# A change to a kernel

A Trainium2 kernel in raw Bass. Each change is traced through the code before it is run; then its result is given, and at the end why.

## The inputs

From the reference program:

~~~python
kernel_name = 'mk_xattn_ffn_d1_seqx_r4_7d5f06'
~~~

The reference program's inputs, by name, type and shape:

~~~text
x: float32 [32, 256, 256]
ctx_1024: float32 [32, 256, 256]
mask_BxS2_bf0: bool [32, 256]
L0_xattn_Wq: float32 [256, 1024]
L0_xattn_Wk: float32 [256, 1024]
L0_xattn_Wv: float32 [256, 1024]
L0_xattn_Wo: float32 [1024, 256]
L0_xattn_bo: float32 [256]
L0_ffn_router_w: float32 [32, 256]
L0_ffn_router_b: float32 [32]
L0_ffn_weights1: float32 [32, 256, 64]
L0_ffn_bias1: float32 [32, 64]
L0_ffn_weights2: float32 [32, 64, 256]
L0_ffn_bias2: float32 [32, 256]
~~~

## The kernel

This version passes the check below. Parts that the changes do not touch are left out, as marked.

~~~python
import numpy as np
import concourse.bass as bass
import concourse.mybir as mybir
F32 = mybir.dt.float32
F32R = mybir.dt.float32r
BF16 = mybir.dt.bfloat16
I32 = mybir.dt.int32
U32 = mybir.dt.uint32
U8 = mybir.dt.uint8
ALU = mybir.AluOpType
ACT = mybir.ActivationFunctionType
AX = mybir.AxisListType
B, N, D, H, DH = 32, 256, 256, 16, 64
INNER = H * DH
E, FH = 32, 64
PAIRS = H // 2
STEPS = B * PAIRS
TOK = B * N
PAGES = (TOK - (E - 1) + 127) // 128 + (E - 1)
ROW = 260
C_MEAN, C_RSTD, C_ID, C_EXP = 256, 257, 258, 259
GRP = 5
NRT, NFW, NFX, NFO = 4, 12, 4, 8
NFH = 3
NGRP = PAGES // GRP
WCOL = 128 + 256 + 1
FLT_MAX = float(np.finfo(np.float32).max)
EPS = 1e-5
ITEMS = [("xT", 0), ("v", 2), ("cT", 0), ("v", 3), ("x2T", 0), ("lg", 0), ("v", 0), ("v", 1)]
AHEAD = 3
SLOTS = 4
NXR = 3
FIRST, LAST = -13, STEPS + 20
def items_of(i):
    row, k = i // PAIRS, i % PAIRS
    out = []
    if 0 <= i + AHEAD < STEPS:
        out.append(("qk", (i + AHEAD) // PAIRS, (i + AHEAD) % PAIRS))
    kind, idx = ITEMS[k]
    out.append((kind, row - 2 if kind in ("x2T", "lg") else row if kind == "v" and idx >= 2 else row + 1, idx))
    return [it for it in out if 0 <= it[1] < B]
def attention_ffn_kernel(nc, x, ctx, mask, wq, wk, wv, wo, bo, rwt, rb, fw, out):
    from contextlib import ExitStack
# ... lines 44 to 46 left out
    order = [it for i in range(FIRST, LAST) for it in items_of(i)]
    seq = {it: n for n, it in enumerate(order)}
    with ExitStack() as c:
        def sb(name, shape, dt=F32):
            return c.enter_context(nc.sbuf_tensor(name, shape, dt))
        def sem(name):
            return c.enter_context(nc.semaphore(name))
        pages = nc.dram_tensor("pages", [PAGES * 128, ROW], F32, kind="Internal").ap()
        pages_g = pages.rearrange("(g p) c -> p g c", p=128)
        W = {n: (sb(n + "h", [128, 2, INNER], F32R), sb(n + "l", [128, 2, INNER], F32R)) for n in ("q", "k", "v")}
        WO = (sb("woh", [128, PAIRS, D], F32R), sb("wol", [128, PAIRS, D], F32R))
        RWT = sb("rwt", [128, 2, E])
        RB = sb("rb", [128, 2, E])
        BO = sb("bo", [128, 2, D])
        ident = sb("ident", [128, 128])
        tri = sb("tri", [128, 128], BF16)
        ones = sb("ones", [128, 128], BF16)
        iota = sb("iota", [128, E])
        iota_i = sb("iotai", [128, E], I32)
        mhalf = sb("mhalf", [128, 2])
        onesf = sb("onesf", [128, E])
        pre = sb("pre", [128, ROW])
        X = sb("x", [128, 2, 2, D])
        CT = sb("ct", [128, 2, 2, D])
        XBO = sb("xbo", [128, 2, 2, D])
        XH = sb("xh", [128, 2, D])
        XT = (sb("xth", [128, 2, 2, N], F32R), sb("xtl", [128, 2, 2, N], F32R))
        CTT = (sb("ctth", [128, 2, 2, N], F32R), sb("cttl", [128, 2, 2, N], F32R))
        QK = sb("qk", [128, SLOTS, 4, N], F32R)
        QK2 = sb("qk2", [128, SLOTS, 2, 2, N], F32R)
        V = sb("v", [128, 2, 2, INNER])
        PBT = sb("pbt", [128, 2, 2, 2, 386])
        PB, PT = PBT[:, 0, :, :, :], PBT[:, 1, :, :, :]
        OT = (sb("oth", [128, 2, N], F32R), sb("otl", [128, 2, N], F32R))
        MK = sb("mk", [128, 2, N], U8)
        MF = sb("mf", [128, N])
        MN = sb("mn", [128, N])
        M = sb("m", [128, 2, 384])
        DG = sb("dg", [128, 2, 128])
        dgr = sb("dgr", [128, 1])
        dg4 = sb("dg4", [128, 2, 2])
        st1, mv1, ve1, rs1 = sb("st1", [128, 2, 6]), sb("mv1", [128, 2, 2]), sb("ve1", [128, 2]), sb("rs1", [128, 2])
        st2, ve2 = sb("st2", [128, 2, 6]), sb("ve2", [128, 2])
        nm, sm, rc = (sb(n, [128, 2, 4]) for n in ("nm", "sm", "rc"))
        sd = sb("sd", [128, 2, 2])
        XR = sb("xr", [128, NXR, 2, ROW])
        XX = sb("xx", [128, 2, 2, D])
        XH2, X2T = XX[:, 0, :, :], XX[:, 1, :, :]
        LG = sb("lg", [128, 2, E])
# ... lines 96 to 98 left out
        OH = sb("oh", [128, 2, E], BF16)
        RK = sb("rk", [128, 2, E])
# ... lines 101 to 114 left out
        xx_flat = XX[:, :, :, :].rearrange("p a t d -> p (a t d)")
        def parts(a, n, count, at=0):
            return [a[:, at + j * n:at + (j + 1) * n] for j in range(count)]
        RT = [a.rearrange("p (g c) -> p g c", g=GRP) for a in parts(v_flat, GRP * ROW, 3) + parts(pbt_flat, GRP * ROW, 1)]
        FW = parts(pbt_flat, WCOL, 4, GRP * ROW) + parts(ct_flat, WCOL, 2) + parts(xbo_flat, WCOL, 2) + parts(xr_flat, WCOL, 4)
        FX = parts(xx_flat, D, 4)
        FXT, FHT = parts(x_flat, D, 2), parts(x_flat, 128, NFH, 2 * D)
        FO = [MF[:, :], MN[:, :], DG[:, :, :].rearrange("p j n -> p (j n)")] + parts(M[:, :, :].rearrange("p j n -> p (j n)"), D, 3) + parts(XH[:, :, :].rearrange("p t d -> p (t d)"), D, 2)
        PIECES = [("q", 0), ("k", 0), ("v", 0), ("q", 1), ("k", 1), ("v", 1), ("o", 0)]
        STG = [v_flat[:, 0:1024], v_flat[:, 1024:2048], pbt_flat[:, 0:1024], pbt_flat[:, 1024:2048], pbt_flat[:, 2048:3072],
               xx_flat[:, :], v_flat[:, 2048:4096]]
        def piece(k, part):
            n, half = PIECES[k]
            if n == "o":
                return STG[k].rearrange("p (c n) -> p c n", c=PAIRS), WO[part][:, :, :]
            return STG[k].rearrange("p (c n) -> p c n", c=2), W[n][part][:, :, half * 512:half * 512 + 512]
        PS = c.enter_context(nc.psum_tensor("ps", [128, 8, 512], F32))
        B_S, B_PT, B_O, B_WO, B_IT = 0, 2, 4, 5, 6
        RKP = PS[:, B_O, 320:320 + 3 * E]
        l_w = [sem(f"l_w{k}") for k in range(len(PIECES))]
        l_qk = [sem(f"l_qk{j}") for j in range(SLOTS)]
        l_c = [sem(f"l_c{j}") for j in range(5)]
        l_x, l_ct, l_mk = ([sem(f"{n}{j}") for j in range(2)] for n in ("l_x", "l_ct", "l_mk"))
        l_pre = [sem(f"l_pre{j}") for j in range(NGRP)]
        p_s, p_it, p_pt, p_pv, p_wo, p_rk = (sem(n) for n in ("p_s", "p_it", "p_pt", "p_pv", "p_wo", "p_rk"))
        a_w, a_ex, a_pt, a_oh, a_xt, a_ct, a_qk, a_v, a_x2t = (
            sem(n) for n in ("a_w", "a_ex", "a_pt", "a_oh", "a_xt", "a_ct", "a_qk", "a_v", "a_x2t"))
        (v_c, v_w, v_mx, v_rc, v_pn, v_ol, v_xt, v_ct, v_st, v_xh, v_dg, v_x2, v_s2, v_xh2, v_lg, v_oh, v_cn, v_sc, v_ad, v_t, v_ql, v_fx, v_m8, v_mi, v_ex) = (
            sem(n) for n in ("v_c", "v_w", "v_mx", "v_rc", "v_pn", "v_ol", "v_xt", "v_ct", "v_st", "v_xh", "v_dg", "v_x2", "v_s2", "v_xh2",
                             "v_lg", "v_oh", "v_cn", "v_sc", "v_ad", "v_t", "v_ql", "v_fx", "v_m8", "v_mi", "v_ex"))
        g_c, g_rs, g_xb, g_m, g_r2, g_id, g_nd, g_a, g_t = (
            sem(n) for n in ("g_c", "g_rs", "g_xb", "g_m", "g_r2", "g_id", "g_nd", "g_a", "g_t"))
        g_sc = [[sem(f"g_sc{j}{t}") for t in range(2)] for j in range(NXR)]
        f_rt = [sem(f"f_rt{j}") for j in range(NRT)]
        f_w = [sem(f"f_w{j}") for j in range(NFW)]
        f_o = [sem(f"f_o{j}") for j in range(NFO)]
        fv_x, fp_t, fa_t, fp_h, fa_h, fp_y, fv_o, fv_1 = (
            sem(n) for n in ("fv_x", "fp_t", "fa_t", "fp_h", "fa_h", "fp_y", "fv_o", "fv_1"))
        def waiter(eng):
            seen = {}
            def need(s, n):
                if n > seen.get(s.name, 0):
                    seen[s.name] = n
                    eng.wait_ge(s, n)
            return need
        def evacuated(n):
            if n < 0:
                return []
            kind, b, idx = order[n]
            return {"xT": [(a_xt, b + 1), (v_xt, b + 1)], "cT": [(a_ct, b + 1), (v_ct, b + 1)],
                    "qk": [(a_qk, PAIRS * b + idx + 1), (v_ql, PAIRS * b + idx + 1)], "v": [(a_v, 4 * b + idx + 1)],
                    "x2T": [(a_x2t, b + 1)], "lg": [(v_lg, b + 1)]}[kind]
        def bank_of(it):
            return B_IT + seq[it] % 2
        def jobs(i, k):
            b, r = divmod(i - k, PAIRS)
            return b if r == 0 and 0 <= b < B else None
        SPLITS = {-5: (0, 1), -3: (2,), -2: (3, 4), -1: (5, 6)}
        K_ST1, K_RS1, K_XH = -12, -10, -9
        K_LOAD, K_M, K_DG, K_XB = -17, -6, -4, -3
        K_X2, K_RS2, K_XH2, K_LG, K_RK, K_PG, K_SCAN, K_ADDR = 11, 13, 19, 21, 24, 25, 26, 27
        block = c.enter_context(nc.Block())
        @block.sync
        def _(sp):
            need = waiter(sp)
            def load(b):
                j = b % 2
                if b >= 2:
                    need(v_xh, 2 * (b - 1))
                    need(g_xb, b - 1)
                sp.dma_start(X[:, j, :, :], x_v[b]).then_inc(l_x[j], 16)
                if b >= 2:
                    need(p_it, seq[("cT", b - 2, 0)] + 1)
                sp.dma_start(CT[:, j, :, :], c_v[b]).then_inc(l_ct[j], 16)
                if b >= 2:
                    need(g_m, 4 * (b - 1))
                sp.dma_start(MK[:, j, :], mask[b].partition_broadcast(128)).then_inc(l_mk[j], 16)
            def spread(i):
                j = i % SLOTS
                need(v_ql, i + 1)
                need(p_s, 2 * (i - SLOTS + 1))
                for h in range(2):
                    own, other = slice(64 * h, 64 * h + 64), slice(64 - 64 * h, 128 - 64 * h)
                    sp.dma_start(QK2[own, j, h, :, :].bitcast(F32), QK[own, j, 0:2, :].bitcast(F32)).then_inc(l_qk[j], 16)
                    sp.dma_start(QK2[other, j, h, :, :].bitcast(F32), QK[own, j, 0:4:3, :].bitcast(F32)).then_inc(l_qk[j], 16)
            def weights(k):
                n, half = PIECES[k]
                src = {"q": wq, "k": wk, "v": wv, "o": wo}[n].rearrange("(c p) n -> p c n", p=128)
                sp.dma_start(piece(k, 0)[0], src if n == "o" else src[:, :, half * 512:half * 512 + 512]).then_inc(l_w[k], 16)
            load(0)
            for k in range(len(PIECES)):
                weights(k)
            load(1)
            sp.dma_start(BO[:, 0, :], bo.partition_broadcast(128)).then_inc(l_c[0], 16)
            sp.dma_start(BO[:, 1, :], bo.partition_broadcast(128)).then_inc(l_c[1], 16)
            sp.dma_start(RWT[:, :, :], rwt.rearrange("(c p) e -> p c e", p=128)).then_inc(l_c[2], 16)
            sp.dma_start(RB[:, 0, :], rb.partition_broadcast(128)).then_inc(l_c[3], 16)
            sp.dma_start(RB[:, 1, :], rb.partition_broadcast(128)).then_inc(l_c[4], 16)
            need(g_c, 2)
            for i in range(FIRST, LAST):
                if 0 <= i + AHEAD < STEPS:
                    spread(i + AHEAD)
                b = jobs(i, K_LOAD)
                if b is not None and b >= 2:
                    load(b)
                if 0 <= i < NGRP:
                    sp.dma_start(pages_g[:, GRP * i:GRP * i + GRP, :],
                                 pre[:, :].unsqueeze(1).to_broadcast([128, GRP, ROW])).then_inc(l_pre[i], 16)
            for j in range(NXR):
# ... lines 224 to 226 left out
            def rows(g):
                if g >= NRT:
                    j0 = GRP * (g - NRT + 1)
                    need(fv_o, j0)
                    for j in range(max(j0 - NFO, 0), j0):
                        need(f_o[j % NFO], 16 * (j // NFO + 1))
                sp.dma_start(RT[g % NRT], pages_g[:, GRP * g:GRP * g + GRP, :]).then_inc(f_rt[g % NRT], 16)
            rows(0)
            rows(1)
            for j in range(PAGES):
# ... lines 237 to 239 left out
                need(f_rt[g % NRT], 16 * (g // NRT + 1))
                e = sp.value_load(RT[g % NRT][0:1, j % GRP, C_EXP:C_EXP + 1].bitcast(I32), min_val=0, max_val=E - 1)
                need(fp_y, j - NFW + 1)
                need(fa_h, j - NFW + 1)
                sp.dma_start(FW[j % NFW], fw[bass.ds(e, 1), :, :]).then_inc(f_w[j % NFW], 16)
            for j in range(NFO):
                need(f_o[j], 16 * len(range(j, PAGES, NFO)))
        @block.tensor
        def _(pe):
            need = waiter(pe)
            need(g_c, 12)
            def product(dst, stat, mov, first, last):
                (sh, sl), (mh, ml) = stat, mov
                pe.matmul(dst, sh, mh, start=first, stop=False)
                pe.matmul(dst, sh, ml, start=False, stop=False)
                return pe.matmul(dst, sl, mh, start=False, stop=last)
            def item(it):
# ... lines 257 to 262 left out
                if kind in ("xT", "cT"):
# ... lines 264 to 269 left out
                    for ch in range(2):
                        for t in range(2):
                            ins = pe.transpose(bank[:, ch * 256 + t * 128:ch * 256 + t * 128 + 128],
                                               src[:, t, ch * 128:ch * 128 + 128], ident[:, :])
                elif kind == "qk":
                    need(v_w, 2 if idx < 4 else 5)
                    need(v_xt, b + 1)
                    need(v_ct, b + 1)
                    for s, (w, a) in enumerate((("q", XT), ("k", CTT))):
                        for ch in range(2):
                            ins = product(bank[:, s * N:s * N + N],
                                          [t[:, ch, idx * 128:idx * 128 + 128] for t in W[w]],
                                          [t[:, j, ch, :] for t in a], ch == 0, ch == 1)
                elif kind == "v":
# ... lines 284 to 286 left out
                    for ch in range(2):
                        ins = product(bank, [a[:, j, ch, t * 128:t * 128 + 128] for a in CTT],
                                      [w[:, ch, half * 512:half * 512 + 512] for w in W["v"]], ch == 0, ch == 1)
                elif kind == "x2T":
                    need(v_xh2, 2 * (b + 1))
                    for ch in range(2):
                        for t in range(2):
                            ins = pe.transpose(bank[:, ch * 256 + t * 128:ch * 256 + t * 128 + 128],
                                               XH2[:, t, ch * 128:ch * 128 + 128], ident[:, :])
                elif kind == "lg":
                    need(l_c[2], 16)
                    need(a_x2t, b + 1)
                    for t in range(2):
                        for ch in range(2):
                            ins = pe.matmul(bank[:, t * E:t * E + E], X2T[:, ch, t * 128:t * 128 + 128], RWT[:, ch, :],
                                            start=ch == 0, stop=ch == 1)
                ins.then_inc(p_it, 1)
            def scores(i):
                j = i % SLOTS
                need(l_qk[j], 64 * (i // SLOTS + 1))
                need(v_mx, 4 * i)
                for qb in range(2):
                    q, n = slice(qb * 128, qb * 128 + 128), 128 + 128 * qb
                    for h in range(2):
                        pe.matmul(PS[:, B_S + h, qb * 128:qb * 128 + n], QK2[:, j, h, 0, q], QK2[:, j, h, 1, 0:n], start=True, stop=False)
                    for h in range(2):
                        r = slice(64 * h, 64 * h + 64)
                        ins = pe.matmul(PS[:, B_S + h, qb * 128:qb * 128 + n], QK[r, j, 2, q], QK[r, j, 1, 0:n], start=False, stop=True)
                        if qb == 1:
                            ins.then_inc(p_s, 1)
            def transposes(i):
                for h in range(2):
                    need(v_pn, 4 * i + 3 + h)
                    need(a_pt, 2 * (i - 1) + h + 1)
                    for k in range(3):
                        ins = pe.transpose(PS[:, B_PT + h, k * 128 + k // 2:k * 128 + k // 2 + 128],
                                           PB[:, i % 2, h, k * 128:k * 128 + 128], ident[:, :])
                    ins.then_inc(p_pt, 1)
            def ranks_of(b):
                i = min(PAIRS * b + K_RK - 2, STEPS)
                need(v_oh, 2 * (b + 1))
                need(a_oh, i)
                need(v_ol, i)
                pe.matmul(RKP[:, 0:E], tri[:, :], OH[:, 0, :], start=True, stop=True)
                pe.matmul(RKP[:, E:2 * E], tri[:, :], OH[:, 1, :], start=True, stop=False)
                pe.matmul(RKP[:, E:2 * E], ones[:, :], OH[:, 0, :], start=False, stop=True)
                pe.matmul(RKP[:, 2 * E:3 * E], ones[:, :], OH[:, 0, :], start=True, stop=False)
                pe.matmul(RKP[:, 2 * E:3 * E], ones[:, :], OH[:, 1, :], start=False, stop=True).then_inc(p_rk, 1)
            def values(i):
                b, p = divmod(i, PAIRS)
# ... lines 337 to 343 left out
                for k in range(2):
                    for h in range(2):
                        col = (2 * p + h) * 64
                        ins = pe.matmul(PS[64 * h:64 * h + 64, B_O, 128 * k:N + 1], V[:, j, k, col:col + 64],
                                        PT[:, i % 2, h, 257 * k:257 + 129 * k], start=k == 0, stop=k == 1)
                ins.then_inc(p_pv, 1)
            def project(i):
                b, p = divmod(i, PAIRS)
# ... lines 352 to 356 left out
                for t in range(2):
                    (oh, ol), (wh, wl) = [a[:, i % 2, t * 128:t * 128 + 128] for a in OT], [w[:, p, :] for w in WO]
                    dst = PS[:, B_WO, t * D:t * D + D]
                    pe.matmul(dst, oh, wh, start=p == 0 and t == 0, stop=False, skip_group_check=True)
                    pe.matmul(dst, oh, wl, start=False, stop=False, skip_group_check=True)
                    ins = pe.matmul(dst, ol, wh, start=False, stop=p == PAIRS - 1, skip_group_check=True)
                ins.then_inc(p_wo, 1)
            for i in range(FIRST, LAST):
                its = items_of(i)
# ... lines 366 to 380 left out
            def f_transposes(j):
                need(fv_x, j + 1)
                if j < 2:
                    need(v_mx, 4 * STEPS)
                need(fa_t, j - 1)
                for ch in range(2):
                    ins = pe.transpose(PS[:, j % 2, ch * 128:ch * 128 + 128], FX[j % NFX][:, ch * 128:ch * 128 + 128], ident[:, :])
                ins.then_inc(fp_t, 1)
            def f_hidden(j):
                need(fa_t, j + 1)
                need(f_w[j % NFW], 16 * (j // NFW + 1))
                need(fa_h, j - NFH + 1)
                for ch in range(2):
                    ins = pe.matmul(PS[0:FH, (2, 3, 6)[j % NFH], 0:128], FW[j % NFW][:, ch * FH:ch * FH + FH], FXT[j % 2][:, ch * 128:ch * 128 + 128],
                                    start=ch == 0, stop=ch == 1)
                ins.then_inc(fp_h, 1)
            def f_out(j):
                need(fa_h, j + 1)
                need(fv_o, j - 2)
                pe.matmul(PS[:, (4, 5, 7)[j % 3], 0:D], FHT[j % NFH][0:FH + 1, :], FW[j % NFW][0:FH + 1, 128:128 + D],
                          start=True, stop=True).then_inc(fp_y, 1)
            need(a_pt, 2 * STEPS)
            need(a_oh, STEPS)
# ... lines 404 to 414 left out
        def _(act):
            need = waiter(act)
            def split(k):
                need(l_w[k], 16)
                src, hi = piece(k, 0)
                act.copy(hi, src).then_inc(a_w, 1)
            def evacuate(it):
                kind, b, idx = it
                if kind == "lg":
                    return
                j = b % 2
                bank = PS[:, bank_of(it), :]
                need(p_it, seq[it] + 1)
                if kind == "xT":
                    act.copy(XT[0][:, j, :, :].rearrange("p c n -> p (c n)"), bank).then_inc(a_xt, 1)
                elif kind == "cT":
                    act.copy(CTT[0][:, j, :, :].rearrange("p c n -> p (c n)"), bank).then_inc(a_ct, 1)
                elif kind == "qk":
                    i = PAIRS * b + idx
                    need(p_s, 2 * (i - SLOTS + 1))
                    act.copy(QK[:, i % SLOTS, 0:2, :].rearrange("p s n -> p (s n)"), bank).then_inc(a_qk, 1)
                elif kind == "v":
                    need(v_w, 2 if b == 0 else 7)
                    t, half = idx % 2, idx // 2
                    act.copy(V[:, j, t, half * 512:half * 512 + 512], bank).then_inc(a_v, 1)
                else:
                    act.copy(X2T[:, :, :].rearrange("p c n -> p (c n)"), bank).then_inc(a_x2t, 1)
            for i in range(FIRST, LAST):
                its = items_of(i)
                for k in SPLITS.get(i, ()):
                    split(k)
                if 0 <= i - 3 < STEPS:
                    k = i - 3
                    need(v_fx, k + 1)
                    need(p_wo, k - 1)
                    act.copy(OT[0][:, k % 2, :], PS[:, B_O, 0:N]).then_inc(a_oh, 1)
                if 0 <= i < STEPS:
                    for h in range(2):
                        for qb in range(2):
                            q = 2 * h + qb
                            need(v_mx, 4 * i + q + 1)
                            need(v_rc, 3 * (i - 1))
                            buf = PB[:, i % 2, h, qb * 128:128 + 256 * qb]
                            act.activation(buf, buf, ACT.Exp, bias=nm[:, i % 2, q:q + 1], scale=-1.0,
                                           accum_out=sm[:, i % 2, q:q + 1]).then_inc(a_ex, 1)
                if 0 <= i - 1 < STEPS:
                    k = i - 1
                    for h in range(2):
                        need(p_pt, 2 * k + h + 1)
                        need(p_pv, k - 1)
                        need(v_w, 5)
                        act.copy(PT[:, k % 2, h, 0:385], PS[:, B_PT + h, 0:385]).then_inc(a_pt, 1)
                for it in its:
                    evacuate(it)
            def f_relu(j):
                need(fp_h, j + 1)
                need(fp_y, j - NFH + 1)
                act.activation(FHT[j % NFH][0:FH, :], PS[0:FH, (2, 3, 6)[j % NFH], 0:128], ACT.Relu,
                               bias=FW[j % NFW][0:FH, WCOL - 1:WCOL], scale=1.0).then_inc(fa_h, 1)
            def f_xt(j):
                need(fp_t, j + 1)
                need(fp_h, j - 1)
                act.copy(FXT[j % 2], PS[:, j % 2, 0:D]).then_inc(fa_t, 1)
            need(p_it, len(order))
            need(fv_1, NFH)
# ... lines 480 to 485 left out
        def _(dve):
            need = waiter(dve)
            at = [0]
            def chain(ins):
                at[0] += 1
                ins.then_inc(v_t, 1)
                need(v_t, at[0])
            dve.memset(ones[:, :], 1.0).then_inc(v_c, 1)
            dve.memset(cnt[:, :, :], 0.0).then_inc(v_c, 1)
            dve.memset(incl[:, :], 0.0).then_inc(v_c, 1)
            dve.memset(PS[:, B_PT:B_PT + 2, 256:257], 0.0).then_inc(v_c, 1)
            def split(k):
                need(a_w, k + 1)
                src, hi = piece(k, 0)
                dve.tensor_tensor(piece(k, 1)[1], src, hi.bitcast(F32), ALU.subtract).then_inc(v_w, 1)
            def qk_low(it):
                i = PAIRS * it[1] + it[2]
                need(a_qk, i + 1)
                dve.tensor_tensor(QK[:, i % SLOTS, 2:4, :].rearrange("p s n -> p (s n)"), PS[:, bank_of(it), :],
                                  QK[:, i % SLOTS, 0:2, :].rearrange("p s n -> p (s n)").bitcast(F32), ALU.subtract).then_inc(v_ql, 1)
            def low(it):
                kind, b, _i = it
                hi, lo, a, v = [t[:, b % 2, :, :] for t in (XT if kind == "xT" else CTT)] + ([a_xt, v_xt] if kind == "xT" else [a_ct, v_ct])
                need(a, b + 1)
                dve.tensor_tensor(lo.rearrange("p c n -> p (c n)"), PS[:, bank_of(it), :],
                                  hi.rearrange("p c n -> p (c n)").bitcast(F32), ALU.subtract).then_inc(v, 1)
            def stats1(b, t):
                need(l_x[b % 2], 16 * (b // 2 + 1))
                need(g_rs, 2 * b)
                need(v_st, 4 * b)
                need(v_xh, 2 * b)
                dve.bn_stats(st1[:, t, :], X[:, b % 2, t, :]).then_inc(v_st, 1)
            def moments1(b):
                for t in range(2):
                    need(v_st, 4 * b + t + 1)
                    dve.bn_aggr(mv1[:, t, :], st1[:, t, :]).then_inc(v_st, 1)
            def norm1(b):
                need(g_rs, 2 * (b + 1))
                need(v_st, 4 * (b + 1))
                if b >= 1:
                    need(p_it, seq[("xT", b - 1, 0)] + 1)
                for t in range(2):
                    dve.tensor_scalar(XH[:, t, :], X[:, b % 2, t, :], mv1[:, t, 0:1], rs1[:, t:t + 1],
                                      ALU.subtract, ALU.mult).then_inc(v_xh, 1)
            def degenerate(b):
                j = b % 2
                need(g_m, 4 * (b + 1))
                need(v_dg, 3 * b)
                need(v_fx, PAIRS * (b - 1))
                need(v_rc, 3 * PAIRS * (b - 1))
                dve.tensor_tensor_scan(DG[:, j, :], MF[:, 0:128], MF[:, 0:128], 1.0, ALU.mult, ALU.min).then_inc(v_dg, 1)
                dve.tensor_reduce(dgr[:, :], M[:, j, 0:128], AX.X, ALU.max).then_inc(v_dg, 1)
                need(v_dg, 3 * b + 2)
                dve.tensor_scalar(dg4[:, j, :], dgr[:, 0:1].to_broadcast([128, 2]),
                                  -FLT_MAX, float(N - 128), ALU.is_equal, ALU.mult).then_inc(v_dg, 1)
            def masked(i):
                b = i // PAIRS
                need(g_m, 4 * (b + 1))
                need(v_w, 5)
                for h in range(2):
                    need(p_s, 2 * i + h + 1)
                    need(p_pt, 2 * (i - 2) + h + 1)
                    need(a_ex, 4 * (i - 1))
                    for qb in range(2):
                        s = slice(qb * 128, 128 + 256 * qb)
                        q = 2 * h + qb
                        dve.tensor_tensor_reduce(out=PB[:, i % 2, h, s], in0=PS[:, B_S + h, s], in1=M[:, b % 2, s], scale=-0.125,
                                                 scalar=FLT_MAX, op0=ALU.add, op1=ALU.min,
                                                 accum_out=nm[:, i % 2, q:q + 1]).then_inc(v_mx, 1)
            def normalise(i):
                b, j = i // PAIRS, i % 2
                need(a_ex, 4 * i + 4)
                need(v_dg, 3 * (b + 1))
                need(v_pn, 4 * (i - 1))
                sums, recs = (t[:, j, :].rearrange("p (h q) -> p h q", q=2) for t in (sm, rc))
                dve.tensor_tensor(sd[:, j, :], sums[:, :, 0], dg4[:, b % 2, :], ALU.add).then_inc(v_rc, 1)
                dve.reciprocal(recs[:, :, 1], sums[:, :, 1]).then_inc(v_rc, 1)
                need(v_rc, 3 * i + 1)
                dve.reciprocal(recs[:, :, 0], sd[:, j, :]).then_inc(v_rc, 1)
                for n, q in enumerate((1, 3, 0, 2)):
                    need(v_rc, 3 * i + (2 if n < 2 else 3))
                    h, qb = q // 2, q % 2
                    buf = PB[:, j, h, qb * 128:128 + 256 * qb]
                    dve.tensor_scalar(buf, buf, rc[:, j, q:q + 1], None, ALU.mult).then_inc(v_pn, 1)
            def mean_rows(k):
                need(p_pv, k + 1)
                need(v_dg, 3 * (k // PAIRS + 1))
                dve.scalar_tensor_tensor(PS[:, B_O, 0:128], DG[:, k // PAIRS % 2, :], PS[:, B_O, N:N + 1], PS[:, B_O, 0:128],
                                         ALU.mult, ALU.add).then_inc(v_fx, 1)
            def o_low(k):
                need(a_oh, k + 1)
                dve.tensor_tensor(OT[1][:, k % 2, :], PS[:, B_O, 0:N], OT[0][:, k % 2, :].bitcast(F32), ALU.subtract).then_inc(v_ol, 1)
            def residual(b):
                j = b % NXR
                need(p_wo, PAIRS * (b + 1))
                need(g_xb, b + 1)
                for t in range(2):
                    need(g_sc[j][t], 16 * (b // NXR))
                dve.tensor_tensor(XR[:, j, :, 0:D], PS[:, B_WO, :].rearrange("p (t d) -> p t d", t=2), XBO[:, b % 2, :, :],
                                  ALU.add).then_inc(v_x2, 1)
            def stats2(b, t):
                need(v_x2, b + 1)
                need(v_s2, 4 * b)
                dve.bn_stats(st2[:, t, :], XR[:, b % NXR, t, 0:D]).then_inc(v_s2, 1)
            def moments2(b):
                for t in range(2):
                    need(v_s2, 4 * b + t + 1)
                    dve.bn_aggr(XR[:, b % NXR, t, C_MEAN:C_RSTD + 1], st2[:, t, :]).then_inc(v_s2, 1)
            def norm2(b):
                j = b % NXR
                need(g_r2, 2 * (b + 1))
                need(v_s2, 4 * (b + 1))
                if b >= 1:
                    need(p_it, seq[("x2T", b - 1, 0)] + 1)
                for t in range(2):
                    dve.tensor_scalar(XH2[:, t, :], XR[:, j, t, 0:D], XR[:, j, t, C_MEAN:C_MEAN + 1], XR[:, j, t, C_RSTD:C_RSTD + 1],
                                      ALU.subtract, ALU.mult).then_inc(v_xh2, 1)
            def logits(b):
                it = ("lg", b, 0)
                need(p_it, seq[it] + 1)
                need(l_c[3], 16)
                need(l_c[4], 16)
                need(v_mi, 2 * b)
                dve.tensor_tensor(LG[:, :, :], PS[:, bank_of(it), 0:2 * E].rearrange("p (t e) -> p t e", t=2), RB[:, :, :],
                                  ALU.add).then_inc(v_lg, 1)
            def greatest(b):
                need(v_lg, b + 1)
                for t in range(2):
                    dve.max(mx8[:, t, :], LG[:, t, :]).then_inc(v_m8, 1)
            def expert(b):
                need(v_m8, 2 * (b + 1))
                need(v_ex, 2 * b)
                for t in range(2):
                    dve.max_index(ix8[:, t, :], mx8[:, t, :], LG[:, t, :]).then_inc(v_mi, 1)
            def expert_out(b):
                need(v_mi, 2 * (b + 1))
                need(v_oh, 2 * b)
                dve.tensor_copy(ixf[:, :], ix8[:, :, 0]).then_inc(v_ex, 1)
                dve.tensor_copy(XR[:, b % NXR, :, C_EXP].bitcast(I32), ix8[:, :, 0]).then_inc(v_ex, 1)
            def one_hot(b):
                need(v_ex, 2 * (b + 1))
                need(v_ad, b)
                need(p_rk, b)
                for t in range(2):
                    dve.tensor_scalar(OH[:, t, :], iota[:, :], ixf[:, t:t + 1], None, ALU.is_equal).then_inc(v_oh, 1)
            def ranks(b):
                need(p_rk, b + 1)
                need(p_pv, min(PAIRS * b + K_RK - 1, STEPS))
                need(g_a, b)
                need(v_cn, 2 * b)
                old, new = cnt[:, b % 2, :], cnt[:, (b + 1) % 2, :]
                dve.tensor_tensor(RK[:, :, :], RKP[:, 0:2 * E].rearrange("p (t e) -> p t e", t=2),
                                  old.unsqueeze(1).to_broadcast([128, 2, E]), ALU.add).then_inc(v_cn, 1)
                dve.tensor_tensor(new, RKP[:, 2 * E:3 * E], old, ALU.add).then_inc(v_cn, 1)
                need(v_cn, 2 * b + 2)
            def scan(b):
                need(g_nd, b + 1)
                need(g_a, b)
                need(v_sc, 2 * b)
                dve.tensor_copy(pages_n[:, :], incl[:, E - 1:E]).then_inc(v_sc, 1)
                need(v_sc, 2 * b + 1)
                dve.tensor_tensor_scan(incl[:, :], onesf[:, :], need_t[:, :], pages_n[:, 0:1], ALU.mult, ALU.add).then_inc(v_sc, 1)
            def addresses(b):
                need(g_a, b + 1)
# ... lines 650 to 652 left out
                for t in range(2):
                    ins = dve.tensor_tensor_reduce(out=pg_s[:, t, :], in0=OH[:, t, :], in1=pg_a[:, t, :], scale=1.0, scalar=0.0,
                                                   op0=ALU.mult, op1=ALU.add, accum_out=adr[:, t:t + 1])
                    at[0] += 1
                    ins.then_inc(v_t, 1)
                need(v_t, at[0])
                dve.tensor_copy(adri[:, :], adr[:, :]).then_inc(v_ad, 1)
# ... lines 660 to 662 left out
            FIRSTLY = ((K_PG, ranks),)
            EARLY = ((K_ST1 + 2, moments1), (K_XH, norm1), (K_DG, degenerate),
                     (K_X2, residual), (K_X2 + 2, moments2), (K_XH2, norm2), (K_LG + 1, greatest), (K_LG + 2, expert_out),
                     (K_SCAN, scan), (K_ADDR, addresses))
            LATE = ((K_ST1, lambda b: stats1(b, 0)), (K_ST1 + 1, lambda b: stats1(b, 1)),
                    (K_X2, lambda b: stats2(b, 0)), (K_X2 + 1, lambda b: stats2(b, 1)),
                    (K_LG, logits), (K_LG + 1, expert), (K_LG + 2, one_hot))
            def run_jobs(i, todo):
                for k, job in todo:
                    b = jobs(i, k)
                    if b is not None:
                        job(b)
# ... lines 675 to 697 left out
            def f_norm(j):
                g = j // GRP
                need(f_rt[g % NRT], 16 * (g // NRT + 1))
                need(fp_t, j - NFX + 1)
                r = RT[g % NRT][:, j % GRP, :]
                dve.tensor_scalar(FX[j % NFX], r[:, 0:D], r[:, C_MEAN:C_MEAN + 1], r[:, C_RSTD:C_RSTD + 1],
                                  ALU.subtract, ALU.mult).then_inc(fv_x, 1)
            def f_final(j):
                need(fp_y, j + 1)
                need(f_o[j % NFO], 16 * (j // NFO))
                dve.scalar_tensor_tensor(FO[j % NFO], PS[:, (4, 5, 7)[j % 3], 0:D], 0.0, RT[j // GRP % NRT][:, j % GRP, 0:D],
                                         ALU.max, ALU.add).then_inc(fv_o, 1)
            need(p_pv, STEPS)
            for k in range(NFH):
# ... lines 712 to 718 left out
        def _(gp):
            need = waiter(gp)
            at = [0]
            def chain(ins):
                at[0] += 1
                ins.then_inc(g_t, 1)
                need(g_t, at[0])
            done = [0]
            def const(ins):
                done[0] += 1
                ins.then_inc(g_c, 1)
                need(g_c, done[0])
            const(gp.memset(pre[:, :], 0.0))
            const(gp.memset(pre[:, C_ID:C_ID + 1].bitcast(I32), TOK))
            const(gp.memset(ident[:, :], 1.0))
            const(gp.affine_select(ident[:, :], ident[:, :], [[-1, 128]], ALU.is_equal, 0.0, base=0, channel_multiplier=1))
            const(gp.memset(tri[:, :], 1.0))
            const(gp.affine_select(tri[:, :], tri[:, :], [[1, 128]], ALU.is_gt, 0.0, base=0, channel_multiplier=-1))
            const(gp.iota(iota_i[:, :], [[1, E]], base=0, channel_multiplier=0))
            const(gp.tensor_copy(iota[:, :], iota_i[:, :]))
            const(gp.memset(mhalf[:, :], -0.5))
            const(gp.memset(lim[:, :], 0.0))
            const(gp.memset(off[:, :], 0.0))
            const(gp.memset(onesf[:, :], 1.0))
            def rstd1(b):
                need(v_st, 4 * (b + 1))
                need(v_xh, 2 * b)
                chain(gp.tensor_scalar(ve1[:, :], mv1[:, :, 1], EPS, None, ALU.add))
                gp.tensor_tensor(rs1[:, :], ve1[:, :], mhalf[:, :], ALU.pow).then_inc(g_rs, 2)
                need(g_rs, 2 * (b + 1))
            def x_bias(b):
                need(l_c[0], 16)
                need(l_c[1], 16)
                need(l_x[b % 2], 16 * (b // 2 + 1))
                need(v_x2, b - 1)
                gp.tensor_tensor(XBO[:, b % 2, :, :], X[:, b % 2, :, :], BO[:, :, :], ALU.add).then_inc(g_xb, 1)
            def mask_tile(b):
                j = b % 2
                need(l_mk[j], 16 * (b // 2 + 1))
                need(v_dg, 3 * b)
                need(v_mx, 4 * PAIRS * (b - 1))
                gp.tensor_copy(MF[:, :], MK[:, j, :]).then_inc(g_m, 1)
                need(g_m, 4 * b + 1)
                gp.tensor_scalar(MN[:, :], MF[:, :], -FLT_MAX, None, ALU.mult).then_inc(g_m, 1)
                need(g_m, 4 * b + 2)
                gp.affine_select(M[:, j, 0:128], MN[:, 0:128], [[-1, 128]], ALU.is_ge, -FLT_MAX, base=0,
                                 channel_multiplier=1).then_inc(g_m, 1)
                gp.affine_select(M[:, j, 128:384], MN[:, :], [[-1, 256]], ALU.is_ge, -FLT_MAX, base=128,
                                 channel_multiplier=1).then_inc(g_m, 1)
                need(g_m, 4 * b + 4)
            def rstd2(b):
                j = b % NXR
                need(v_s2, 4 * (b + 1))
                gp.tensor_scalar(ve2[:, :], XR[:, j, :, C_RSTD], EPS, None, ALU.add).then_inc(g_r2, 1)
                need(g_r2, 2 * b + 1)
                gp.tensor_tensor(XR[:, j, :, C_RSTD], ve2[:, :], mhalf[:, :], ALU.pow).then_inc(g_r2, 1)
                gp.iota(XR[:, j, :, C_ID].bitcast(I32), [[128, 2]], base=N * b, channel_multiplier=1).then_inc(g_id, 1)
            def new_pages(b):
                need(v_cn, 2 * b + 2)
                need(v_sc, 2 * b)
                chain(gp.tensor_tensor(pg_d[:, :], cnt[:, (b + 1) % 2, :], lim[:, :], ALU.subtract))
                chain(gp.tensor_scalar(pg_n1[:, :], pg_d[:, :], 0.0, None, ALU.is_gt))
                chain(gp.tensor_scalar(pg_n2[:, :], pg_d[:, :], 128.0, None, ALU.is_gt))
                gp.tensor_tensor(need_t[:, :], pg_n1[:, :], pg_n2[:, :], ALU.add).then_inc(g_nd, 1)
                need(g_nd, b + 1)
            def two(a):
                return a[:, :].unsqueeze(1).to_broadcast([128, 2, E])
            def place(b):
                need(v_sc, 2 * (b + 1))
# ... lines 788 to 795 left out
                need(v_ad, b)
                gp.tensor_tensor(pg_a[:, :, :], pg_a0[:, :, :], pg_gd[:, :, :], ALU.add).then_inc(g_a, 1)
                need(g_a, b + 1)
                chain(gp.tensor_tensor(pg_nD[:, :], pg_n1[:, :], pg_D[:, :], ALU.mult))
# ... lines 800 to 802 left out
            def dispatch(b):
                need(v_ad, b + 1)
                need(g_id, b + 1)
                for g in range(NGRP):
                    need(l_pre[g], 16)
                for t in range(2):
                    gp.indirect_dma_start(pages[:, :], bass.IndirectOffsetOnAxis(adri[:, t:t + 1], 0), XR[:, b % NXR, t, :], None,
                                          bounds_check=PAGES * 128 - 1, oob_is_err=False).then_inc(g_sc[b % NXR][t], 16)
            for i in range(FIRST, LAST):
                for k, job in ((K_RS1, rstd1), (K_M, mask_tile), (K_XB, x_bias), (K_RS2, rstd2), (K_PG, new_pages),
# ... lines 813 to 816 left out
            for j in range(PAGES):
                need(fv_o, j + 1)
                gp.indirect_dma_start(out_v, bass.IndirectOffsetOnAxis(RT[j // GRP % NRT][:, j % GRP, C_ID:C_ID + 1].bitcast(I32), 0), FO[j % NFO], None,
                                      bounds_check=TOK - 1, oob_is_err=False).then_inc(f_o[j % NFO], 16)
_OUTS = [((B, N, D), "float32")]
def kernel(x, ctx_1024, mask_BxS2_bf0, L0_xattn_Wq, L0_xattn_Wk, L0_xattn_Wv, L0_xattn_Wo, L0_xattn_bo, L0_ffn_router_w,
# ... lines 823 to 837 left out
    for name, a in given.items():
        a = _np.ascontiguousarray(a)
        arrays[f"in_{name}_dram"] = a
        args.append(nc.dram_tensor(f"in_{name}_dram", a.shape, _mybir.dt.from_np(a.dtype), kind="ExternalInput").ap())
    for i, (shape, dtype) in enumerate(_OUTS):
        args.append(nc.dram_tensor(f"out_{i}_dram", shape, _mybir.dt.from_np(_np.dtype(dtype)), kind="ExternalOutput").ap())
# ... lines 844 to 847 left out
~~~

## The check

Each version is built for the chip and then run in the instruction-level simulator with its race detector on. The run must end, and the outputs must be finite and agree with the reference within bounds. A version can fail by a data race, a semaphore race, a deadlock, NaN or inf, wrong values, a read of memory that it has not written, or a refusal by the build. The simulator fills memory that was never written with NaN and refuses most reads of bytes that still belong to an earlier tile. The race detector takes semaphore waits and drains, with what follows from them, as order. Queue order serves between TensorE's matmuls and transposes, except in the row-tile case below; on another engine it does not order a compute instruction's write after an earlier compute instruction's read, whatever the distance. It also counts as data races, when nothing orders them, two engines on one PSUM bank and 32-partition quadrant, reads included; two matmuls from different row tiles of one tiling mode into one bank and quadrant; and two Pool instructions in which different Q7 cores both read or both write the same 16 partitions, the cores being counted from each operand's start partition. A wait on an engine's compute instruction covers its earlier compute instructions. Most reads of SBUF or PSUM bytes last written under another tensor's name are refused, padding included.

## Change 1, to the kernel above

~~~diff
--- before.py
+++ after.py
@@ -74,6 +74,7 @@
         CTT = (sb("ctth", [128, 2, 2, N], F32R), sb("cttl", [128, 2, 2, N], F32R))
         QK = sb("qk", [128, SLOTS, 4, N], F32R)
         QK2 = sb("qk2", [128, SLOTS, 2, 2, N], F32R)
+        KD = sb("kd", [128, SLOTS, 2, N], F32R)
         V = sb("v", [128, 2, 2, INNER])
         PBT = sb("pbt", [128, 2, 2, 2, 386])
         PB, PT = PBT[:, 0, :, :, :], PBT[:, 1, :, :, :]
@@ -142,8 +143,8 @@
         (v_c, v_w, v_mx, v_rc, v_pn, v_ol, v_xt, v_ct, v_st, v_xh, v_dg, v_x2, v_s2, v_xh2, v_lg, v_oh, v_cn, v_sc, v_ad, v_t, v_ql, v_fx, v_m8, v_mi, v_ex) = (
             sem(n) for n in ("v_c", "v_w", "v_mx", "v_rc", "v_pn", "v_ol", "v_xt", "v_ct", "v_st", "v_xh", "v_dg", "v_x2", "v_s2", "v_xh2",
                              "v_lg", "v_oh", "v_cn", "v_sc", "v_ad", "v_t", "v_ql", "v_fx", "v_m8", "v_mi", "v_ex"))
-        g_c, g_rs, g_xb, g_m, g_r2, g_id, g_nd, g_a, g_t = (
-            sem(n) for n in ("g_c", "g_rs", "g_xb", "g_m", "g_r2", "g_id", "g_nd", "g_a", "g_t"))
+        g_c, g_rs, g_xb, g_m, g_r2, g_id, g_nd, g_a, g_t, g_kd = (
+            sem(n) for n in ("g_c", "g_rs", "g_xb", "g_m", "g_r2", "g_id", "g_nd", "g_a", "g_t", "g_kd"))
         g_sc = [[sem(f"g_sc{j}{t}") for t in range(2)] for j in range(NXR)]
         f_rt = [sem(f"f_rt{j}") for j in range(NRT)]
         f_w = [sem(f"f_w{j}") for j in range(NFW)]
@@ -191,12 +192,14 @@
                 sp.dma_start(MK[:, j, :], mask[b].partition_broadcast(128)).then_inc(l_mk[j], 16)
             def spread(i):
                 j = i % SLOTS
+                need(g_kd, 1)
                 need(v_ql, i + 1)
                 need(p_s, 2 * (i - SLOTS + 1))
                 for h in range(2):
                     own, other = slice(64 * h, 64 * h + 64), slice(64 - 64 * h, 128 - 64 * h)
                     sp.dma_start(QK2[own, j, h, :, :].bitcast(F32), QK[own, j, 0:2, :].bitcast(F32)).then_inc(l_qk[j], 16)
                     sp.dma_start(QK2[other, j, h, :, :].bitcast(F32), QK[own, j, 0:4:3, :].bitcast(F32)).then_inc(l_qk[j], 16)
+                    sp.dma_start(KD[own, j, :, 128 * h:128 * h + 128].bitcast(F32), QK[own, j, 1:4:2, 0:128].bitcast(F32)).then_inc(l_qk[j], 16)
             def weights(k):
                 n, half = PIECES[k]
                 src = {"q": wq, "k": wk, "v": wv, "o": wo}[n].rearrange("(c p) n -> p c n", p=128)
@@ -303,17 +306,16 @@
                 ins.then_inc(p_it, 1)
             def scores(i):
                 j = i % SLOTS
-                need(l_qk[j], 64 * (i // SLOTS + 1))
+                need(l_qk[j], 96 * (i // SLOTS + 1))
                 need(v_mx, 4 * i)
-                for qb in range(2):
-                    q, n = slice(qb * 128, qb * 128 + 128), 128 + 128 * qb
-                    for h in range(2):
-                        pe.matmul(PS[:, B_S + h, qb * 128:qb * 128 + n], QK2[:, j, h, 0, q], QK2[:, j, h, 1, 0:n], start=True, stop=False)
-                    for h in range(2):
-                        r = slice(64 * h, 64 * h + 64)
-                        ins = pe.matmul(PS[:, B_S + h, qb * 128:qb * 128 + n], QK[r, j, 2, q], QK[r, j, 1, 0:n], start=False, stop=True)
-                        if qb == 1:
-                            ins.then_inc(p_s, 1)
+                for n, (q, k) in enumerate(((0, 0), (0, 1), (2, 0))):
+                    ins = pe.matmul(PS[:, B_S, 0:N], QK[:, j, q, 0:128], KD[:, j, k, :], start=n == 0, stop=n == 2)
+                ins.then_inc(p_s, 1)
+                for h in range(2):
+                    pe.matmul(PS[:, B_S + 1, h * N:h * N + N], QK2[:, j, h, 0, 128:N], QK2[:, j, h, 1, :], start=True, stop=False)
+                    r = slice(64 * h, 64 * h + 64)
+                    ins = pe.matmul(PS[:, B_S + 1, h * N:h * N + N], QK[r, j, 2, 128:N], QK[r, j, 1, :], start=False, stop=True)
+                ins.then_inc(p_s, 1)
             def transposes(i):
                 for h in range(2):
                     need(v_pn, 4 * i + 3 + h)
@@ -449,10 +451,10 @@
                     need(p_wo, k - 1)
                     act.copy(OT[0][:, k % 2, :], PS[:, B_O, 0:N]).then_inc(a_oh, 1)
                 if 0 <= i < STEPS:
-                    for h in range(2):
-                        for qb in range(2):
+                    for qb in range(2):
+                        for h in range(2):
                             q = 2 * h + qb
-                            need(v_mx, 4 * i + q + 1)
+                            need(v_mx, 4 * i + 2 * qb + h + 1)
                             need(v_rc, 3 * (i - 1))
                             buf = PB[:, i % 2, h, qb * 128:128 + 256 * qb]
                             act.activation(buf, buf, ACT.Exp, bias=nm[:, i % 2, q:q + 1], scale=-1.0,
@@ -542,15 +544,15 @@
                 b = i // PAIRS
                 need(g_m, 4 * (b + 1))
                 need(v_w, 5)
-                for h in range(2):
-                    need(p_s, 2 * i + h + 1)
-                    need(p_pt, 2 * (i - 2) + h + 1)
-                    need(a_ex, 4 * (i - 1))
-                    for qb in range(2):
-                        s = slice(qb * 128, 128 + 256 * qb)
+                need(p_pt, 2 * (i - 1))
+                need(a_ex, 4 * (i - 1))
+                for qb in range(2):
+                    need(p_s, 2 * i + qb + 1)
+                    s, n = slice(qb * 128, 128 + 256 * qb), 128 + 128 * qb
+                    for h in range(2):
                         q = 2 * h + qb
-                        dve.tensor_tensor_reduce(out=PB[:, i % 2, h, s], in0=PS[:, B_S + h, s], in1=M[:, b % 2, s], scale=-0.125,
-                                                 scalar=FLT_MAX, op0=ALU.add, op1=ALU.min,
+                        dve.tensor_tensor_reduce(out=PB[:, i % 2, h, s], in0=PS[:, B_S + qb, h * n:h * n + n], in1=M[:, b % 2, s],
+                                                 scale=-0.125, scalar=FLT_MAX, op0=ALU.add, op1=ALU.min,
                                                  accum_out=nm[:, i % 2, q:q + 1]).then_inc(v_mx, 1)
             def normalise(i):
                 b, j = i // PAIRS, i % 2
@@ -740,6 +742,7 @@
             const(gp.memset(lim[:, :], 0.0))
             const(gp.memset(off[:, :], 0.0))
             const(gp.memset(onesf[:, :], 1.0))
+            gp.memset(KD[:, :, :, :], 0.0).then_inc(g_kd, 1)
             def rstd1(b):
                 need(v_st, 4 * (b + 1))
                 need(v_xh, 2 * b)
~~~

### Trace

1. The hunks, in order.
 - `KD`: new SBUF tensor [128, 4, 2, 256] F32R, 8192 bytes a partition.
 - `g_kd`: new semaphore.
 - `spread`: a wait on `g_kd`, and one more DMA per head from `QK` to `KD`, counted on `l_qk[j]`.
 - `scores`: wait raised from 64 to 96 per round; bank 0 takes query block 0 of both heads through `KD`, bank 1 takes query block 1 of both heads; `p_s` now counts query blocks.
 - ACT exponentials: loop order becomes `qb` outer, `h` inner; the wait becomes `4 * i + 2 * qb + h + 1`.
 - `masked`: same loop order, banks by `qb`, `p_pt` wait hoisted.
 - Pool: `gp.memset(KD...)` increments `g_kd`.

2. Space and semaphores. The printed tensors come to about 184.5 KB: weights 65536, `QK` and `QK2` 32768, `XT` and `CTT` 16384, `V` 16384, `PBT` 12352, the rest about 41 KB. With 8192 more this is near 193 KB against about 208 KiB, or 212992 bytes. The left-out tensors work on [128, E] shapes by their uses, so the margin is comfortable. PAGES is 64 + 31 = 95 and NGRP is 19; the semaphores come to about 129 of the 256 on the core, of which some are reserved.

3. Does the `KD` content give the right scores? `QK` slots are 0 = q high, 1 = k high (ACT copy), 2 = q low, 3 = k low (`qk_low`). `1:4:2` picks 1 and 3, so `KD[own, j, 0]` is k high and `[1]` is k low, keys 0 to 127, in columns 128h to 128h+127. The other half of each column block stays zero. The pairs (0,0), (0,1), (2,0) give qh·kh + qh·kl + ql·kh, contracted over 128 partitions with the zeros removing the other head. Head h lands in bank 0 at 128h. The old code formed the same three products through `QK2` plus `QK[r, j, 2]`. The values match.

4. Bank 1: head h takes queries 128 to 255 against keys 0 to 255, at columns 256h to 256h+255, total 512 fp32 = 2048 bytes, exactly one bank. `masked` reads `h * n : h * n + n` with n = 128 in bank 0 and n = 256 in bank 1; `s` is 0:128 or 128:384, so the widths are 128 and 256. Shapes agree.

5. Does the second `start=True` in bank 1 destroy head 0? The Trainium skill's PSUM page says a first matmul clears written bits over the whole bank, not data. Head 0's group is start, then its closing matmul, before head 1's start is issued. Nothing accumulates into head 0 afterwards, so the cleared bits do no harm. Bank 0 is a single group of three.

6. Row tiles. Head 0's closing matmul reads `QK[0:64]`, row tile 0; head 1's reads `QK[64:128]`, row tile 64. Both now write bank 1 on all four quadrants; before, they wrote banks 0 and 1. Is this the forbidden pair? The issue order is: full 128-row (h=0), rows 0-63 (h=0), full 128-row (h=1) from `QK2[:, j, h, 0, 128:N]`, rows 64-127 (h=1). The two half-row matmuls are never neighbours: a full-height matmul, of another tiling mode, stands between them. Queue order serves from rows 0-63 to the full matmul and from the full matmul to rows 64-127, neither being a pair of row tiles in one mode, and the order follows through. The tensor engine page of the Trainium skill says matmuls start and complete in program order. The next trip's first write to bank 1 is again full height, and it waits for `v_mx` 4(i+1). This closes if the detector accepts the chain; it stays the most exposed spot.

7. `l_qk` counts. `spread` now issues 6 DMAs, 96 per trip. For i = 0, slot 0: wait 96. For i = 4: wait 192. For i = 255, slot 3: 96·64 = 6144. `spread(4)` waits `p_s` 2, which is `scores(0)` complete, and `scores(0)` waited 96; so increments of two rounds never overlap in one slot. Every wait asks for the full count.

8. Who writes `KD` before the first read? The Pool memset covers all four slots once, then `g_kd` 1, then SP's `need(g_kd, 1)` before any `KD` DMA, then `l_qk`, then PE. The zero halves reach PE along the same chain. Overwriting slot j at i waits `need(p_s, 2 * (i - SLOTS + 1))`, so the matmuls that read the slot are done. The memset has no wait ahead of it other than the Pool constants, so SP cannot hang there.

9. New read of `QK`. The DMA reads slots 1 and 3 after `need(v_ql, i + 1)`; `v_ql` itself follows `a_qk`. PE newly reads slot 0 directly, ordered through `l_qk` behind those. ACT's rewrite for i + 4 waits `p_s` 2(i + 1), behind `scores(i)`, which waited for all six DMAs. Closed for both readers.

10. `p_s` and PSUM reads. `masked(i)` reads bank 0 after 2i+1 and bank 1 after 2i+2. The first increment is on the third bank-0 matmul, the second on the last bank-1 matmul. PE may write bank 1 while DVE reads bank 0; these are different banks. `scores(i+1)` waits `need(v_mx, 4 * i)` at its own index, so all four reads are finished. Other users of `p_s` in print ask for whole pairs.

11. ACT against DVE order. `masked` produces (qb,h) = (0,0), (0,1), (1,0), (1,1) as v_mx 4i+1 to 4i+4. ACT waits 4i + 2qb + h + 1: 1, 2, 3, 4 in the same sequence. At i = 0 and i = 255 (1021 to 1024) they match. `q = 2h + qb` still indexes `nm` and `sm`, and `normalise` waits for all four exponentials.

12. `need(p_pt, 2 * (i - 1))` equals the old h=1 value 2(i-2)+2, and covers both heads of `PB[:, i % 2]` from trip i-2. The wait only comes two instructions sooner; `transposes(i-2)` depends on `v_pn` of i-2, not on `masked(i)`, so no cycle appears.

13. Operand legality. The `KD` DMA has [64, 2, 128] on both sides, with partitions in dim 0 and F32 views on an SP queue. The moving operand is 256 columns. The Pool memset writes F32R with 0.0 in SBUF; the Trainium skill does not say whether a memset may have that dtype, so a small build risk remains. Its Pool neighbours begin at partition 0, so each core keeps its own partitions.

14. Weighing: no certain fault was found. The riskiest new access is the pair of half-row matmuls into bank 1, closed by the full-height `pe.matmul(PS[:, B_S + 1, h * N:h * N + N], QK2[...], start=True...)` between them. The left-out lines (addresses, item, kernel, place, project, values) are not touched by the diff. The forecast is a pass, with a data race at that bank as the main alternative.

Verdict before the run: it passes the check (chance of passing: 70 in 100).

### Result

The version was refused by the build.

~~~text
AssertionError: memset: ap has dtype dt.float32r, which MEMSET cannot write (the compiler back end fails NEFF generation with NCC_IXCG864, an ISA check); memset a float32 bitcast of the access pattern instead, ap.bitcast(dt.float32), which fills it with the constant's float32 bits (a float32r matmul truncates the low 12 mantissa bits of whatever the tile holds)
  line 847, in kernel: attention_ffn_kernel(nc, *args)
  line 720, in attention_ffn_kernel: @block.gpsimd
  line 745, in _: gp.memset(KD[:, :, :, :], 0.0).then_inc(g_kd, 1)
~~~

## Trying a fix

Step 13 of the trace named this risk. The message's line 745 is `gp.memset(KD[:, :, :, :], 0.0)`, in the block of line 720; `KD` is declared `F32R`, its dt.float32r, which MEMSET cannot write. The operand needs an F32 view; the matmuls need `KD` itself unchanged.

~~~diff
--- before.py
+++ after.py
@@ -743,5 +743,5 @@
             const(gp.memset(off[:, :], 0.0))
             const(gp.memset(onesf[:, :], 1.0))
-            gp.memset(KD[:, :, :, :], 0.0).then_inc(g_kd, 1)
+            gp.memset(KD[:, :, :, :].bitcast(F32), 0.0).then_inc(g_kd, 1)
             def rstd1(b):
                 need(v_st, 4 * (b + 1))
~~~

The F32 view fills the same 8192 bytes a partition with zero bits, and zero loses nothing when the matmul truncates it. `g_kd`, the DMAs and every count stay as they are. The refusal came before any simulation, so a second fault may appear: the half-height matmuls of the two heads now share bank 1, with only a full-height matmul between them. A pass is still the likelier result. Chance of passing: 69 in 100.

The patched version failed with a data race.

~~~text
PsumBankConflict: PSUM bank conflict (core 0): PE WRITE(ps) and the earlier PE WRITE(ps) both use PSUM bank 1, partitions 0-31, and nothing orders them: the earlier instruction is PE instruction #61 and engine PE is only synchronized with PE instructions through #38. PSUM collision: two Tensor Engine matmuls from different row tiles (stationary operands at SBUF partitions 0 and 64, tiling mode 64x128) write the same PSUM bank quadrant (partitions 0-127 and 0-127) without ordering. The PE array runs different row tiles of one tiling mode concurrently; on trn2 this is NRT error 1004 (PSUM_COLLISION) at 4 or more fp32 columns per matmul and silently wrong sums at 1-2 columns. Order the two with a semaphore wait, or put them on different banks. (neuron-cc's scheduler fences such pairs, in a pass concourse does not run; Tile serializes the accesses to each PSUM bank.)
[cut]
~~~

### A second try, on top of the first

The first fault is gone; the run now shows one that the refusal hid. The message names two matmuls into bank 1 with stationary operands at partitions 0 and 64, mode 64x128. In `scores` these are the closing matmuls on `QK[r, j, 2, 128:N]`: `r` is 0:64, then 64:128, and the change sends both to `B_S + 1`, where `B_S + h` kept them apart. Step 6 relied on the full-height matmul between them, but it is no wait, and TensorE queue order does not serve across row tiles of one tiling mode in one bank and quadrant. The earlier one is #61, while order reaches only #38. A repair can make the second wait for the first, or put them on different banks. The query-block banks are the change's aim, so a semaphore fits. Between trips, `need(v_mx, 4 * i)` already orders them through `p_s`.

~~~diff
--- before.py
+++ after.py
@@ -138,5 +138,5 @@
         l_x, l_ct, l_mk = ([sem(f"{n}{j}") for j in range(2)] for n in ("l_x", "l_ct", "l_mk"))
         l_pre = [sem(f"l_pre{j}") for j in range(NGRP)]
-        p_s, p_it, p_pt, p_pv, p_wo, p_rk = (sem(n) for n in ("p_s", "p_it", "p_pt", "p_pv", "p_wo", "p_rk"))
+        p_s, p_it, p_pt, p_pv, p_wo, p_rk, p_sh = (sem(n) for n in ("p_s", "p_it", "p_pt", "p_pv", "p_wo", "p_rk", "p_sh"))
         a_w, a_ex, a_pt, a_oh, a_xt, a_ct, a_qk, a_v, a_x2t = (
             sem(n) for n in ("a_w", "a_ex", "a_pt", "a_oh", "a_xt", "a_ct", "a_qk", "a_v", "a_x2t"))
@@ -315,5 +315,9 @@
                     pe.matmul(PS[:, B_S + 1, h * N:h * N + N], QK2[:, j, h, 0, 128:N], QK2[:, j, h, 1, :], start=True, stop=False)
                     r = slice(64 * h, 64 * h + 64)
+                    if h == 1:
+                        need(p_sh, i + 1)
                     ins = pe.matmul(PS[:, B_S + 1, h * N:h * N + N], QK[r, j, 2, 128:N], QK[r, j, 1, :], start=False, stop=True)
+                    if h == 0:
+                        ins.then_inc(p_sh, 1)
                 ins.then_inc(p_s, 1)
             def transposes(i):
~~~

Head 0's closing matmul raises `p_sh` to i + 1, and head 1's waits for that count, so the two row tiles are ordered. The producer is earlier in the same queue, so the wait cannot deadlock; the next increment follows it, so the count cannot race. One semaphore is added to about 129. A further hidden fault or wrong values remain possible, but the products and the other counts hold on reading. Chance of passing: 85 in 100.

The patched version passed the check.

The pass confirms that the float32 fill and the `p_sh` wait together satisfy the check; the patched version was not run on a chip. The wait cures the second fault, because head 1's closing matmul now starts only after head 0's has completed. Query blocks per bank and `KD` stay.

## Why change 1 failed

The rule that decides the refusal comes from the message: MEMSET cannot write float32r, and a float32 view of the same bytes is what it accepts. The view leaves the tensor float32r for the matmul, and 0.0 is the same zero pattern in both. Before the change there was no `KD` to fill, and the other printed Pool memsets are not shown to have float32r targets.

The second fault has its own rule, given in the check and in the second message: different row tiles of one tiling mode must not write one bank and quadrant at the same time, and software has to order them. Step 6 built a chain of queue order through a matmul of another mode. The run with the float32 fill shows that this chain is not counted as order between the two ends; the run with `p_sh` shows that a semaphore wait is.

On a chip. The build refuses this version, so no program exists and nothing reaches a chip.

The trace in hindsight. Step 13 reached the exact operand, "The Pool memset writes F32R with 0.0 in SBUF", but left it as "a small build risk", and step 14 dropped it from the weighing.

The printed code held a hint. The DMAs in `spread` carry `.bitcast(F32)`, and so do the float32r inputs of the DVE subtractions in `split`, `low`, `qk_low` and `o_low`. No printed memset fills a float32r tensor, so the new line had no precedent. The hint does not prove the rule, because ACT copies and DVE outputs write float32r directly.

Step 6 found the other exposed spot and closed it wrongly. It cited program order for matmuls, although the check excepts row tiles from queue order, and took a full-height matmul between the two as a fence. It should have looked for a wait between them, and there was none. Step 14 repeated that closing and forecast a pass on it; it was right to keep a data race at that bank as an alternative, but the refusal hid it until the patched version of the first try ran.

To carry over. When a change adds a memset, compare the dtype of the access pattern it is given with what MEMSET can write: float32r is refused, and a float32 bitcast of the same bytes is accepted. When a change brings two row tiles of one mode into one PSUM bank and quadrant, look for a semaphore wait or a drain that orders them, directly or through other engines; queue order, even with a matmul of another mode in between, is no substitute.
